# A change to a kernel

A Trainium2 kernel in raw Bass. Each change is traced through the code before it is run; then its result is given, and at the end why.

## The inputs

From the reference program:

~~~python
kernel_name = 'mk_seq_postln_d1_jaxref_r8_c7cab3'
_drawn_inputs = setup_inputs
def setup_inputs(seed: int=0):
    np.random.seed(seed)
    _w = jnp.asarray
    def _L0_attn_setup():
        import jax, jax.numpy as jnp
        import numpy as np
        B, S, D = (2, 256, 512)
        NH, NKV = (32, 8)
        HD = D // NH
        N_REP = NH // NKV
        key = jax.random.key(seed)
        ks = jax.random.split(key, 5)
        scale = 0.02
        return {'x': jax.random.normal(ks[0], (B, S, D), dtype=jnp.float32), 'wq': jax.random.normal(ks[1], (D, NH * HD), dtype=jnp.float32) * scale, 'wk': jax.random.normal(ks[2], (D, NKV * HD), dtype=jnp.float32) * scale, 'wv': jax.random.normal(ks[3], (D, NKV * HD), dtype=jnp.float32) * scale, 'wo': jax.random.normal(ks[4], (NH * HD, D), dtype=jnp.float32) * scale}
    _L0_attn_in = _L0_attn_setup()
    def _L0_ffn_setup():
        import jax, jax.numpy as jnp
        import numpy as np
        DIM = 512
        INTER = 1792
        SPARSITY = 32
        RANK = 16
        key = jax.random.key(seed)
        ks = jax.random.split(key, 5)
        B, T = (32, 1)
        x = jax.random.normal(ks[0], (B, T, DIM), dtype=jnp.float32)
        c1_w = jax.random.normal(ks[1], (RANK, DIM), dtype=jnp.float32) * (1.0 / np.sqrt(DIM))
        c2_w = jax.random.normal(ks[2], (INTER, RANK), dtype=jnp.float32) * (1.0 / np.sqrt(RANK))
        w1 = jax.random.normal(ks[3], (INTER, DIM), dtype=jnp.float32) * (1.0 / np.sqrt(DIM))
        w2t = jax.random.normal(ks[4], (INTER, DIM), dtype=jnp.float32) * (1.0 / np.sqrt(INTER))
        return {'x': x, 'c1_w': c1_w, 'c2_w': c2_w, 'w1': w1, 'w2t': w2t}
    _L0_ffn_in = _L0_ffn_setup()
    _d = {'L0_attn_x': _L0_attn_in['x'], 'L0_attn_wq': _L0_attn_in['wq'], 'L0_attn_wk': _L0_attn_in['wk'], 'L0_attn_wv': _L0_attn_in['wv'], 'L0_attn_wo': _L0_attn_in['wo'], 'L0_ffn_c1_w': _L0_ffn_in['c1_w'], 'L0_ffn_c2_w': _L0_ffn_in['c2_w'], 'L0_ffn_w1': _L0_ffn_in['w1'], 'L0_ffn_w2t': _L0_ffn_in['w2t']}
    _x0 = _d['L0_attn_x']
    _d['L0_attn_x'] = jax.random.normal(jax.random.fold_in(jax.random.key(seed), 1), (4, 512, 512), dtype=_x0.dtype)
    del _x0
    return _d
def setup_inputs(seed=0):
    import zlib
    import numpy as np
    out = dict(_drawn_inputs(seed))
    spreads = {}
    factors = {'L0_attn_wq': 6.906, 'L0_attn_wk': 6.764, 'L0_attn_wv': 3.314, 'L0_attn_wo': 3.225}
    for name, (base, spread) in spreads.items():
        noise = np.random.default_rng([zlib.crc32(name.encode()), seed]).standard_normal(out[name].shape)
        drawn = base * np.exp(spread * noise) if base else spread * noise
        out[name] = jnp.asarray(drawn.astype(out[name].dtype))
    for name, factor in factors.items():
        out[name] = (out[name] * factor).astype(out[name].dtype)
    return out
~~~

## The kernel

This version passes the check below. Parts that the changes do not touch are left out, as marked.

~~~python
import concourse.bass as bass
from concourse import mybir
from contextlib import ExitStack
F32 = mybir.dt.float32
F32R = mybir.dt.float32r
BF16 = mybir.dt.bfloat16
ALU = mybir.AluOpType
ACT = mybir.ActivationFunctionType
AX = mybir.AxisListType
P = 128
NB = 4
S = 512
D = 512
NH, NKV = 32, 8
HD = D // NH
REP = NH // NKV
KT = D // P
TT = S // P
KV = NKV * HD
INTER, BLK, RANK = 1792, 32, 16
MT = INTER // P
CH = 448
NC = INTER // CH
EPS = 1e-5
DMA = 16
STACK = 3 * HD
SHIFT = STACK
ROWS = STACK + 2
VW = 2 * HD
VG = NKV // 2
Q_UNIT = 2 * 2 * HD * 2 * S
K_UNIT = STACK * S
V_HALF = P * TT * VG * VW
SUMS = P * S
NU = NB * NKV
def _scratch(nc, name, n):
    return nc.dram_tensor(name, (n,), F32, kind="Internal").ap()
def _projection_memory(nc):
    with ExitStack() as ctx:
        sb = lambda name, shape, dt=F32: ctx.enter_context(nc.sbuf_tensor(name, shape, dt))
        WQ = D + 2 * KV
        return dict(
            w_raw=sb("w_raw", [P, KT, WQ]), w_h=sb("w_h", [P, KT, WQ], F32R), w_l=sb("w_l", [P, KT, WQ], F32R),
            x_raw=[sb(f"x_raw{j}", [P, KT, S]) for j in range(2)],
            x_h=[sb(f"x_h{j}", [P, KT, S], F32R) for j in range(2)],
            x_l=[sb(f"x_l{j}", [P, KT, S], F32R) for j in range(2)],
            wo_raw=sb("wo_raw", [P, REP, D]), c1_raw=sb("c1_raw", [P, KT, 80]), c2_raw=sb("c2_raw", [80, INTER]),
            parts=[sb(f"parts{j}", [P, 2, S], F32R) for j in range(3)],
            v_rows=sb("v_rows", [P, S]), v_new=sb("v_new", [P, TT, NKV, VW]))
def _attend(nc, x, xT, w_qkv, wo, c1, c2, w1, dram, x1, projection, keep):
    qs, ks, vs, sums, rden = dram
    w1_h, w1_l, c1_h, c1_l, c2_s, ident, xt_h, xt_l, u, wo_h, wo_l = keep
    w_raw, w_h, w_l, x_raw, x_h, x_l, wo_raw, c1_raw, c2_raw, parts, v_rows, v_new = projection.values()
    att_h, att_l = xt_h[1], xt_l[1]
    QR = 4
    TASKS = REP + 2
    LAST = NB * TASKS
    FRONT = LAST - TASKS
    FIRST_MAXIMA = FRONT - 8
    with ExitStack() as ctx:
        sb = lambda name, shape, dt=F32: ctx.enter_context(nc.sbuf_tensor(name, shape, dt))
        sem = lambda name: ctx.enter_context(nc.semaphore(name))
        sems = lambda name, n: [sem(f"{name}{j}") for j in range(n)]
        ps = lambda name, shape: ctx.enter_context(nc.psum_tensor(name, shape, F32))
# ... lines 65 to 82 left out
        ps_x = ps("ps_x", [P, S])
        bank = [(*ps_st, ps_pv)[i % 3] if i < FRONT else ps_x for i in range(LAST)]
        w_in, w_high, w_split = sems("w_in", KT), sem("w_high"), sem("w_split")
        xt_in, x_high, x_split = [sems(f"xt_in{j}_", KT) for j in range(2)], sem("x_high"), sem("x_split")
        projected, high_out, evacuated = sem("projected"), sem("high_out"), sem("evacuated")
        v_copied, v_turned = sem("v_copied"), sem("v_turned")
        ones_set, part_out, v_out = sem("ones_set"), sems("part_out", 3), sem("v_out")
        pre_in, pre_zero, pre = sem("pre_in"), sem("pre_zero"), sem("pre")
        unit_in, v_in, shift_in = sems("unit_in", QR), sems("v_in", 2), sems("shift_in", QR)
        max_mm, max_red = sem("max_mm"), sem("max_red")
# ... lines 93 to 105 left out
        LOADS = 6
        SHIFT_TASK = 3
        NEXT_X = {(0, TASKS - 1): 2, (2, 3): 3}
        LATE_AT = ((0, -1), (0, 2), (1, 0), (1, 2), (2, 0), (2, 2))
        WO_AT = ((5, 0), (5, 2), (6, 0), (6, 2))
        HIGH_AT = ((3, 2), (3, 3), (4, 0), (4, 1))
        block = ctx.enter_context(nc.Block())
        def parts_out(m, j):
            return sum(2 if i % (REP + 1) == REP else 1 for i in range(m) if i % 3 == j)
        def maxima_at(b, s):
            at = 2 * (TASKS * b + s - FIRST_MAXIMA)
            end = 16 if TASKS * b + s == FRONT - 1 else at + 2
            return [divmod(i, 8) for i in range(at, end) if i >= 0]
        def score_bank(n, r):
            return ps_max[r % 2][:, 1] if n >= NU - 2 and r >= 2 else ps_st[r % 2][:]
        def in_sbuf(b, s):
            return TASKS * b + (s + 1 if s > 1 or b == NB - 1 else 2 - s)
        def projections_done(eng):
            eng.wait_ge(evacuated, LAST)
            for j in range(3):
                eng.wait_ge(part_out[j], DMA * parts_out(NB * (REP + 1), j))
            eng.wait_ge(v_out, 2 * DMA * NB)
            eng.wait_ge(pre, 6)
        @block.sync
        def _(sp):
            def load_x(b, k):
                if b >= 2:
                    sp.wait_ge(x_split, KT * (b - 1))
                sp.dma_start(x_raw[b % 2][:, k], xT[b, k * P:(k + 1) * P]).then_inc(xt_in[b % 2][k], DMA)
            def store_projection(b, s):
                sp.wait_ge(evacuated, in_sbuf(b, s))
# ... lines 137 to 145 left out
                if s < REP:
                    dst = qs[b * NKV * Q_UNIT:(b + 1) * NKV * Q_UNIT].rearrange(
                        "(p a s j t) -> a j p s t", p=P, a=2, s=2, j=2)[s % 2, s // 2]
                    sp.dma_start(dst, src).then_inc(part_out[j], DMA)
                else:
                    dst = ks[b * NKV * K_UNIT:(b + 1) * NKV * K_UNIT].rearrange("(p s t) -> p s t", p=P, s=3)
                    sp.dma_start(dst[:, 0], src[:, 0]).then_inc(part_out[j], DMA)
# ... lines 153 to 168 left out
                        sp.dma_start(dst.bitcast(F32), src).then_inc(unit_in[j], DMA)
            def load_v(f):
                if f >= 2:
                    sp.wait_ge(pv_done, TT * VG * (f - 1))
                sp.wait_ge(v_out, 2 * DMA * (f // 2 + 1))
                sp.dma_start(v[f % 2][:].rearrange("p k g c -> p (k g c)"),
                             vs[f * V_HALF:(f + 1) * V_HALF].rearrange("(p c) -> p c", p=P)).then_inc(v_in[f % 2], DMA)
            def send_shift(n):
                sp.wait_ge(shift_ready, n + 1)
                for a in range(2):
                    sp.dma_start(q[n % QR][64 * a + SHIFT:64 * a + SHIFT + 2].bitcast(F32),
                                 shift[n % 2][4 * a:4 * a + 4].bitcast(F32)
                                 ).then_inc(shift_in[n % QR], DMA)
            def store_unit(n):
                sp.wait_ge(stage_ready, n + 1)
                sp.dma_start(sums[n * SUMS:(n + 1) * SUMS].rearrange("(p t) -> p t", p=P), stage[n % 2][:]
                             ).then_inc(stage_out[n % 2], DMA)
            def load_sums(n):
                b, g = n // NKV, n % NKV
                if g == 0 and b:
                    sp.wait_ge(att_split, REP * b)
                sp.wait_ge(stage_out[n % 2], DMA * (n // 2 + 1))
                src = sums[n * SUMS:(n + 1) * SUMS].rearrange("(r h d t) -> h d r t", r=REP, h=2, d=HD)
                sp.dma_start(att[HD * g:HD * (g + 1)], src[0]).then_inc(sums_in, DMA)
                sp.dma_start(den[HD * g:HD * (g + 1)], src[1, 0].rearrange("r (n t) -> r n t", t=P)
                             ).then_inc(sums_in, DMA)
            def spread_reciprocals(b):
                at = b * NH * S
                sp.wait_ge(inverted, b + 1)
                sp.dma_start(rden[at:at + NH * S].rearrange("(p t) -> p t", p=P), inv_den[:]).then_inc(rden_out, DMA)
                sp.wait_ge(rden_out, DMA * (b + 1))
                sp.dma_start(inv[:].rearrange("p r t -> p (r t)"),
                             rden[at:at + NH * S].rearrange("(g o t) -> g o t", g=NKV, o=1).broadcast_to(
                                 [NKV, HD, REP * S])).then_inc(inv_in, DMA)
            def load_residual(b, t):
                i = b * TT + t
                if i >= 2:
                    sp.wait_ge(y_ready, i - 1)
                sp.dma_start(x_sb[i % 2][:], x[i * P * D:(i + 1) * P * D].rearrange("(p d) -> p d", p=P)
                             ).then_inc(x_in[i % 2], DMA)
            def store_x1(b):
                sp.wait_ge(x1_ready, TT * (b + 1))
                sp.dma_start(x1[b * S * D:(b + 1) * S * D].rearrange("(t p d) -> p t d", t=TT, p=P),
                             y[:]).then_inc(x1_out, DMA)
            def load_f(t):
                if t < 2:
                    sp.wait_ge(y_ready, TT * (NB - 1))
                    sp.wait_ge(x1_out, DMA)
                else:
                    sp.wait_ge(turned_mm, t - 1)
                sp.dma_start(x_sb[t % 2][:], x1[t * P * D:(t + 1) * P * D].rearrange("(p d) -> p d", p=P)
                             ).then_inc(f_in[t % 2], DMA)
            for k in range(KT):
                load_x(0, k)
                sp.dma_start(w_raw[:, k], w_qkv[k * P:(k + 1) * P]).then_inc(w_in[k], DMA)
            for k in range(KT):
                load_x(1, k)
            for k in range(KT):
                load_x(2, k)
            for b in range(NB - 1):
                for s in range(TASKS):
                    store_projection(b, s)
                    if b == NB - 2 and s == SHIFT_TASK:
                        send_shift(0)
                    if b == 1 and s in (1, 3):
                        load_unit(1 + (1, 3).index(s))
                if b == 0:
                    load_unit(0)
                if b == 1:
                    load_v(0)
                    load_v(1)
                    for k in range(KT):
                        load_x(3, k)
            for n in range(NU):
                b, g = n // NKV, n % NKV
                if n == NU - 1:
                    load_f(0)
                    load_f(1)
                if n:
                    store_unit(n - 1)
                if n + 3 < NU:
                    load_unit(n + 3)
                if g % VG == 1 and 1 < n // VG + 1 < 2 * NB:
                    load_v(n // VG + 1)
                if n + 1 < NU:
                    send_shift(n + 1)
                for t in range(TT):
                    if b and WO_AT[t][0] == g + 1:
                        load_residual(b - 1, t)
                if n == NU - 1:
                    load_f(2)
                    load_f(3)
                for t in range(TASKS):
                    if not b and LATE_AT[t][0] == g:
                        store_projection(NB - 1, t)
                if n == 4:
                    projections_done(sp)
                for i in {2: (), 3: (), 4: (n - 4, n - 3, n - 2)}.get(g, (n - 2,)):
                    if 0 <= i < NU - NKV:
                        load_sums(i)
                if b and g == 2:
                    spread_reciprocals(b - 1)
                if b > 1 and g == 0:
                    store_x1(b - 2)
            store_unit(NU - 1)
            store_x1(NB - 2)
            for j in range(2):
                sp.wait_ge(stage_out[j], NU // 2 * DMA)
            sp.wait_ge(x1_out, (NB - 1) * DMA)
        @block.gpsimd
        def _(pool):
            nc.gpsimd.memset(neg_half[:], -0.5).then_inc(powers_set, 1)
            nc.gpsimd.memset(c1_raw[:], 0.0).then_inc(pre_zero, 1)
            nc.gpsimd.memset(c2_raw[:], 0.0).then_inc(pre_zero, 1)
            pool.dma_start(wo_raw[:], wo.rearrange("(r p) n -> p r n", p=P)).then_inc(pre_in, DMA)
            pool.wait_ge(pre_zero, 2)
            for n in range(3):
                pool.dma_start(c1_raw[:, :, 32 * n:32 * n + RANK],
                               c1.rearrange("(k p) n -> p k n", p=P)).then_inc(pre_in, DMA)
                pool.dma_start(c2_raw[32 * n:32 * n + RANK, :], c2).then_inc(pre_in, DMA)
            pool.wait_ge(pre_in, 7 * DMA)
            nc.gpsimd.tensor_copy(wo_h[:], wo_raw[:]).then_inc(pre, 1)
            nc.gpsimd.tensor_copy(c1_h[:], c1_raw[:]).then_inc(pre, 1)
            nc.gpsimd.tensor_copy(c2_s[:], c2_raw[:]).then_inc(pre, 1)
            pool.wait_ge(pre, 3)
            nc.gpsimd.tensor_tensor(wo_l[:], wo_raw[:], wo_h[:].bitcast(F32), ALU.subtract).then_inc(pre, 1)
            nc.gpsimd.tensor_tensor(c1_l[:], c1_raw[:], c1_h[:].bitcast(F32), ALU.subtract).then_inc(pre, 1)
            pool.wait_ge(pre, 5)
            nc.gpsimd.tensor_tensor(c2_s[64:80], c2_raw[64:80], c2_s[64:80].bitcast(F32),
                                    ALU.subtract).then_inc(pre, 1)
            w1_v = w1.rearrange("(k p) n -> p k n", p=P)
            projections_done(pool)
            def load_w1(i):
                if i >= 2:
                    pool.wait_ge(w1_low, i - 1)
                pool.dma_start(w1_raw[i % 2][:], w1_v[:, i // NC, (i % NC) * CH:(i % NC + 1) * CH]
                               ).then_inc(w1_in[i % 2], DMA)
            load_w1(0)
            for i in range(KT * NC):
                if i + 1 < KT * NC:
                    load_w1(i + 1)
                k, c = i // NC, i % NC
                pool.wait_ge(w1_in[i % 2], DMA * (i // 2 + 1))
                nc.gpsimd.tensor_copy(w1_h[:, k, c * CH:(c + 1) * CH], w1_raw[i % 2][:]).then_inc(w1_high, 1)
                pool.wait_ge(w1_high, i + 1)
                nc.gpsimd.tensor_tensor(w1_l[:, k, c * CH:(c + 1) * CH], w1_raw[i % 2][:],
                                        w1_h[:, k, c * CH:(c + 1) * CH].bitcast(F32),
                                        ALU.subtract).then_inc(w1_low, 1)
            pool.wait_ge(powers_set, 1)
            for b in range(NB - 1):
                pool.wait_ge(inv_in, DMA * (b + 1))
                for r in range(REP):
                    nc.gpsimd.tensor_tensor(att[:, r], att[:, r], inv[:, r], ALU.mult).then_inc(att_scaled, 1)
                for r in range(REP):
                    pool.wait_ge(att_high, REP * b + r + 1)
                    nc.gpsimd.tensor_tensor(att_l[:, r], att[:, r], att_h[:, r].bitcast(F32), ALU.subtract
                                            ).then_inc(att_split, 1)
                pool.wait_ge(var_ready, b + 1)
                nc.gpsimd.tensor_tensor(rstd[:], var[:], neg_half[:], ALU.pow).then_inc(rstd_ready, 1)
        @block.scalar
        def _(act):
            def high_x(b, k):
                act.wait_ge(xt_in[b % 2][k], DMA * (b // 2 + 1))
                if b >= 2 and k == 0:
                    act.wait_ge(projected, TASKS * (b - 1))
                nc.scalar.activation(x_h[b % 2][:, k], x_raw[b % 2][:, k], ACT.Copy).then_inc(x_high, 1)
            def copy_v(b):
                act.wait_ge(projected, TASKS * b + 1)
                if b:
                    act.wait_ge(v_turned, b)
                nc.scalar.activation(v_rows[:], bank[TASKS * b][:], ACT.Copy).then_inc(v_copied, 1)
            def high_projection(b, s):
                i = TASKS * b + s
                m = (REP + 1) * b + s - 1
                act.wait_ge(projected, i + 1)
                if m >= 3:
                    act.wait_ge(part_out[m % 3], DMA * parts_out(m, m % 3))
                nc.scalar.activation(parts[m % 3][:, 0], bank[i][:], ACT.Copy).then_inc(high_out, 1)
            def turn_shift(n):
                act.wait_ge(max_turned, n + 1)
                if n >= 2:
                    act.wait_ge(shift_in[(n - 2) % QR], 2 * DMA * ((n - 2) // QR + 1))
                nc.scalar.activation(shift[n % 2][:], ps_x[0:8], ACT.Copy).then_inc(shift_ready, 1)
            def take_sums(n):
                act.wait_ge(pv_done, TT * (n + 1))
                if n >= 2:
                    act.wait_ge(stage_out[n % 2], DMA * (n // 2))
                nc.scalar.activation(stage[n % 2][:], ps_pv[:], ACT.Copy).then_inc(stage_ready, 1)
            def high_att(b, r):
                act.wait_ge(att_scaled, REP * b + r + 1)
                if b and r == 0:
                    act.wait_ge(wo_done, TT * b)
                nc.scalar.activation(att_h[:, r], att[:, r], ACT.Copy).then_inc(att_high, 1)
            for k in range(KT):
                high_x(0, k)
                act.wait_ge(w_in[k], DMA)
                nc.scalar.activation(w_h[:, k], w_raw[:, k], ACT.Copy).then_inc(w_high, 1)
            for k in range(KT):
                high_x(1, k)
            for b in range(NB - 1):
                copy_v(b)
                for s in range(1, TASKS):
                    high_projection(b, s)
                    if b == NB - 2 and s == SHIFT_TASK:
                        turn_shift(0)
                    if (b, s) in NEXT_X:
                        for k in range(KT):
                            high_x(NEXT_X[b, s], k)
            copy_v(NB - 1)
            for n in range(NU):
                b, g = n // NKV, n % NKV
                for kt in range(TT):
                    for r in range(REP):
                        i = (n * TT + kt) * REP + r
                        if r == 2 and not b and (g, kt) in LATE_AT[1:]:
                            high_projection(NB - 1, LATE_AT.index((g, kt)))
                        act.wait_ge(st_mm, i + 1)
                        if r == 0 and n * TT + kt >= 2:
                            act.wait_ge(pv_done, n * TT + kt - 1)
                        nc.scalar.activation(probs[kt % 2][:, r], score_bank(n, r), ACT.Exp,
                                             scale=float(HD) ** -0.5).then_inc(exp_done, 1)
                        if b and r == 2 and (g, kt) in HIGH_AT:
                            high_att(b - 1, HIGH_AT.index((g, kt)))
                    if kt == 0:
                        if n:
                            take_sums(n - 1)
                    if kt == 1 and n + 1 < NU:
                        turn_shift(n + 1)
            take_sums(NU - 1)
        @block.vector
        def _(dve):
            def low_x(b, k):
                dve.wait_ge(x_high, KT * b + k + 1)
                nc.vector.tensor_tensor(x_l[b % 2][:, k], x_raw[b % 2][:, k], x_h[b % 2][:, k].bitcast(F32),
                                        ALU.subtract).then_inc(x_split, 1)
            def row_max(n, i):
                dve.wait_ge(max_mm, 8 * n + i + 1)
                if n and i == 0:
                    dve.wait_ge(max_split, n)
                nc.vector.tensor_reduce(neg_max[:, i // 2, :, i % 2], ps_max[i % 2][:], AX.X, ALU.max,
                                        negate=True).then_inc(max_red, 1)
            def split_max(n):
                dve.wait_ge(max_red, 8 * (n + 1))
                if n:
                    dve.wait_ge(max_turned, n)
                nc.vector.tensor_copy(max_parts[:, :, :, 0], neg_max[:]).then_inc(max_high, 1)
                dve.wait_ge(max_high, n + 1)
                nc.vector.tensor_tensor(max_parts[:, :, :, 1], neg_max[:], max_parts[:, :, :, 0].bitcast(F32),
                                        ALU.subtract).then_inc(max_split, 1)
            def invert(b):
                dve.wait_ge(sums_in, 2 * DMA * NKV * (b + 1))
                if b:
                    dve.wait_ge(rden_out, DMA * b)
                nc.vector.reciprocal(inv_den[:], den[:]).then_inc(inverted, 1)
            def add_tile(b, t):
                i = b * TT + t
                dve.wait_ge(wo_done, i + 1)
                dve.wait_ge(x_in[i % 2], DMA * (i // 2 + 1))
                if b and t == 0:
                    dve.wait_ge(x1_out, DMA * b)
                nc.vector.tensor_tensor(y[:, t], ps_x[:], x_sb[i % 2][:], ALU.add).then_inc(y_ready, 1)
                dve.wait_ge(y_ready, i + 1)
                nc.vector.bn_stats(stats[:, t], y[:, t]).then_inc(stat_done, 1)
                dve.wait_ge(stat_done, i + 1)
                nc.vector.bn_aggr(mv[:, t], stats[:, t]).then_inc(aggr_done, 1)
            def variance(b):
                dve.wait_ge(aggr_done, TT * (b + 1))
                nc.vector.tensor_scalar(var[:], mv[:, :, 1], EPS, None, ALU.add).then_inc(var_ready, 1)
            def norm(b, t):
                dve.wait_ge(rstd_ready, b + 1)
                nc.vector.tensor_scalar(y[:, t], y[:, t], mv[:, t, 0:1], rstd[:, t:t + 1],
                                        ALU.subtract, ALU.mult).then_inc(x1_ready, 1)
            def evacuate(b, s):
                i = TASKS * b + s
                if s:
                    m = (REP + 1) * b + s - 1
                    dve.wait_ge(high_out, m + 1)
                    nc.vector.tensor_tensor(parts[m % 3][:, 1], bank[i][:], parts[m % 3][:, 0].bitcast(F32),
                                            ALU.subtract).then_inc(evacuated, 1)
                else:
                    dve.wait_ge(v_turned, b + 1)
                    if b:
                        dve.wait_ge(v_out, 2 * DMA * b)
                    nc.vector.tensor_copy(v_new[:, :, :, 0:HD],
                                          ps_x[:].rearrange("p (k g d) -> p k g d", k=TT, g=NKV)
                                          ).then_inc(evacuated, 1)
            for j in range(QR):
                for a in range(2):
                    nc.vector.memset(k_[j][64 * a + 32:64 * a + 64].bitcast(F32), 1.0).then_inc(ones_set, 1)
            nc.vector.memset(v_new[:, :, :, HD:VW], 1.0).then_inc(ones_set, 1)
            for k in range(KT):
                low_x(0, k)
                dve.wait_ge(w_high, k + 1)
                nc.vector.tensor_tensor(w_l[:, k], w_raw[:, k], w_h[:, k].bitcast(F32),
                                        ALU.subtract).then_inc(w_split, 1)
            for k in range(KT):
                low_x(1, k)
            for b in range(NB - 1):
                for s in range(TASKS):
                    if s < 2:
                        evacuate(b, 1 - s)
                    else:
                        evacuate(b, s)
                    for n, i in maxima_at(b, s):
                        row_max(n, i)
                        if (n, i) == (0, 7):
                            split_max(0)
                    if (b, s) in NEXT_X:
                        for k in range(KT):
                            low_x(NEXT_X[b, s], k)
            split_max(1)
            for n in range(NU):
                b, g = n // NKV, n % NKV
                if n + 2 < NU:
                    for i in range(8):
                        row_max(n + 2, i)
                        if not b and i % 2 == 0 and (g, i // 2) in LATE_AT[1:]:
                            evacuate(NB - 1, LATE_AT.index((g, i // 2)))
                        if not b and i % 2 == 0 and (g, i // 2 - 1) == LATE_AT[0]:
                            evacuate(NB - 1, 0)
                        if b and (g, i) == (2, 0):
                            invert(b - 1)
                        if b and i % 2 == 0 and (g, i // 2) in WO_AT:
                            add_tile(b - 1, WO_AT.index((g, i // 2)))
                        if b and g == 7 and i >= 4:
                            norm(b - 1, i - 4)
                    split_max(n + 2)
                if b and g == 6:
                    if n + 2 >= NU:
                        for t in range(2, TT):
                            add_tile(b - 1, t)
                    variance(b - 1)
                if n == NU - 1:
                    for t in range(TT):
                        norm(b - 1, t)
            for t in range(TT):
                dst = [part[0][:, :, t * P:(t + 1) * P] for part in (xt_h, xt_l)]
                src = ps_max[t % 2][:, 0].rearrange("p (k t) -> p k t", k=KT)
                dve.wait_ge(turned_mm, t + 1)
                nc.vector.tensor_copy(dst[0], src).then_inc(turned_high, 1)
                dve.wait_ge(turned_high, t + 1)
                nc.vector.tensor_tensor(dst[1], src, dst[0].bitcast(F32), ALU.subtract).then_inc(turned, 1)
            dve.wait_ge(turned_mm, TT + 1)
            nc.vector.tensor_copy(u[:], ps_max[0][0:80, 0]).then_inc(turned_high, 1)
            dve.wait_ge(turned_high, TT + 1)
            nc.vector.tensor_tensor(u[32:32 + RANK], ps_max[0][32:32 + RANK, 0],
                                    u[32:32 + RANK].bitcast(F32), ALU.subtract).then_inc(turned, 1)
        @block.tensor
        def _(pe):
            def project(b, s):
                i = TASKS * b + s
                xs, ws = (x_h, x_h, x_l), (w_h, w_l, w_h)
                if i >= 3:
                    pe.wait_ge(evacuated, i - 2 if i < FRONT else i)
                at = (s - 1) * P if s else D + KV
                for k in range(KT):
                    if s == 0:
                        pe.wait_ge(x_split, KT * b + k + 1)
                        if b == 0:
                            pe.wait_ge(w_split, k + 1)
                    for n in range(3):
                        last = nc.tensor.matmul(bank[i][:], ws[n][:, k, at:at + P], xs[n][b % 2][:, k],
                                                start=(k == 0 and n == 0), stop=(k == KT - 1 and n == 2))
                last.then_inc(projected, 1)
            def turn_v(b):
                pe.wait_ge(v_copied, b + 1)
                if 0 < b < NB - 1:
                    pe.wait_ge(evacuated, in_sbuf(b - 1, 0))
                for t in range(TT):
                    last = nc.tensor.transpose(ps_x[:, t * P:(t + 1) * P], v_rows[:, t * P:(t + 1) * P], ident[:])
                last.then_inc(v_turned, 1)
            def scores(n, i, a):
                if n >= NU:
                    return
                if a == 0:
                    if i == 0:
                        pe.wait_ge(unit_in[n % QR], LOADS * DMA * (n // QR + 1))
                    if 8 * n + i >= 2:
                        pe.wait_ge(max_red, 8 * n + i - 1)
                t, j = i // 2, i % 2
                mm = nc.tensor.matmul(ps_max[i % 2][:, a], q[n % QR][64 * a:64 * a + STACK, j, t * P:(t + 1) * P],
                                      k_[n % QR][64 * a:64 * a + STACK, :], start=True, stop=True)
                if a == 1:
                    mm.then_inc(max_mm, 1)
            def turn_max(n):
                pe.wait_ge(max_split, n + 1)
                b, g = (n - 1) // NKV, (n - 1) % NKV
                tiles = TT * (b - 1) + sum(at <= (g, 1) for at in WO_AT)
                if tiles > 0:
                    pe.wait_ge(y_ready, tiles)
                elif n == 0:
                    pe.wait_ge(evacuated, in_sbuf(NB - 2, 0))
                else:
                    pe.wait_ge(evacuated, FRONT + sum(at <= (n - 1, 1) for at in LATE_AT))
                if n >= 1:
                    pe.wait_ge(shift_ready, n)
                for t in range(TT):
                    last = nc.tensor.transpose(ps_x[0:8, t * P:(t + 1) * P],
                                               max_parts[:, t].rearrange("p a h j -> p (a h j)").bitcast(F32), ident[:])
                last.then_inc(max_turned, 1)
            def scores_t(n, kt, r):
                i = (n * TT + kt) * REP + r
                if kt == 0 and r == 0:
                    pe.wait_ge(shift_in[n % QR], 2 * DMA * (n // QR + 1))
                if i < 2:
                    pe.wait_ge(evacuated, FRONT - 2 + i)
                elif n < NU - 2 or (n, kt) == (NU - 2, 0):
                    pe.wait_ge(exp_done, i - 1)
                    if r == 2 and n == NU - 2:
                        pe.wait_ge(max_red, 8 * NU)
                else:
                    pe.wait_ge(exp_done, i - 3)
                a, j = r % 2, r // 2
                nc.tensor.matmul(score_bank(n, r), k_[n % QR][64 * a:64 * a + ROWS, kt * P:(kt + 1) * P],
                                 q[n % QR][64 * a:64 * a + ROWS, j, :], start=True, stop=True).then_inc(st_mm, 1)
            def weigh(n, kt):
                f, g = n // VG, n % VG
                pe.wait_ge(exp_done, (n * TT + kt + 1) * REP)
                if kt == 0 and n:
                    pe.wait_ge(stage_ready, n)
                elif kt == 0:
                    pe.wait_ge(evacuated, FRONT)
                if kt == 0 and g == 0:
                    pe.wait_ge(v_in[f % 2], DMA * (f // 2 + 1))
                for r in range(REP):
                    last = nc.tensor.matmul(ps_pv[32 * r:32 * r + VW], v[f % 2][:, kt, g], probs[kt % 2][:, r],
                                            start=(kt == 0), stop=(kt == TT - 1))
                last.then_inc(pv_done, 1)
            def project_out(b, t, turns):
                i = b * TT + t
                if t == 0:
                    pe.wait_ge(att_split, REP * (b + 1))
                    if b == 0:
                        pe.wait_ge(pre, 6)
                if i:
                    pe.wait_ge(y_ready, i)
                pe.wait_ge(shift_ready, turns)
                for r in range(REP):
                    for n, (a, w) in enumerate(((att_h, wo_h), (att_h, wo_l), (att_l, wo_h))):
                        last = nc.tensor.matmul(ps_x[:], a[:, r, t * P:(t + 1) * P], w[:, r],
                                                start=(r == 0 and n == 0), stop=(r == REP - 1 and n == 2))
                last.then_inc(wo_done, 1)
            def turn_x(t):
                pe.wait_ge(f_in[t % 2], DMA * (t // 2 + 1))
                if t >= 2:
                    pe.wait_ge(turned, t - 1)
                elif t == 0:
                    pe.wait_ge(max_red, 8 * NU)
                for k in range(KT):
                    last = nc.tensor.transpose(ps_max[t % 2][:, 0, k * P:(k + 1) * P], x_sb[t % 2][:, k * P:(k + 1) * P],
                                               ident[:])
                last.then_inc(turned_mm, 1)
# ... lines 621 to 666 left out
def _feed_forward(nc, x, x1, out, w2, sums, rden, keep, ident16, first):
    w1_h, w1_l, c1_h, c1_l, c2_s, ident, xt_h, xt_l, u, wo_h, wo_l = keep
    att_h, att_l = xt_h[1], xt_l[1]
    U = TT
    W2_OWN = MT - REP
    marks = lambda c, t: TT + 1 + c * TT + t
    with ExitStack() as ctx:
        sb = lambda name, shape, dt=F32: ctx.enter_context(nc.sbuf_tensor(name, shape, dt))
        sem = lambda name: ctx.enter_context(nc.semaphore(name))
        ps = lambda name, shape, dt=F32: ctx.enter_context(nc.psum_tensor(name, shape, dt))
# ... lines 677 to 713 left out
        def slot_steps(b, m):
# ... lines 715 to 720 left out
            if b == 0:
                ahead = {9: (0, 1), 10: (2, 3), 11: (U, marks(0, 0)), 12: (marks(0, 1), marks(0, 2)),
                         13: (marks(0, 3),)}
                if 4 <= m < 4 + TT:
                    out.append(("wo", NB - 1, m - 4))
            else:
                ahead = {2: (0,), 3: (1,), 4: (2,), 5: (3,), **late}
            if b < NB - 1:
                out += [("prep", b + 1, s) for s in ahead.get(m, ())]
            return out
        ORDER = [("prep", 0, marks(0, t)) for t in range(TT)]
        ORDER += [step for b in range(NB) for m in range(MT) for step in slot_steps(b, m)]
        def w2_tile(own, late, m):
            return own[:, m] if m < W2_OWN else late[:, m - W2_OWN]
        def number(b, s, kind="prep"):
            return ORDER.index((kind, b, s)) if (kind, b, s) in ORDER else -1
        def halves(n):
            return sum(step[0] == "prep" for step in ORDER[:n + 1])
        @block.sync
        def _(sp):
            def load_x(b, t):
                i = b * TT + t
                if i >= TT + 2:
                    bb, tt = divmod(i - 2, TT)
                    sp.wait_ge(prep_mm, number(bb, tt) + 1)
                sp.dma_start(x_sb[t % 2][:], x1[i * P * D:(i + 1) * P * D].rearrange("(p d) -> p d", p=P)
                             ).then_inc(x_in[t % 2], DMA)
            def load_w2(m):
                if m >= 2:
                    sp.wait_ge(w2_low, m - 1)
                sp.dma_start(w2_raw[m % 2][:], w2[m * P:(m + 1) * P]).then_inc(w2_in[m % 2], DMA)
            def load_y(round_, src):
                if round_ > 1:
                    sp.wait_ge(out_sent, DMA * (round_ - 1))
                elif round_:
                    sp.wait_ge(x1_out, DMA)
                else:
                    sp.wait_ge(att_split, REP)
                sp.dma_start(y[:], src.rearrange("(t p d) -> p t d", t=TT, p=P)).then_inc(y_in, DMA)
            def store(round_, dst, done):
                sp.wait_ge(out_ready, TT * (round_ + 1))
                sp.dma_start(dst.rearrange("(t p d) -> p t d", t=TT, p=P), y[:]).then_inc(done, DMA)
# ... lines 763 to 778 left out
            for b in range(NB):
                for m in range(MT):
                    if b == 0 and m == 2:
                        load_y(0, flat(x, NB - 1))
                    at = 7 if b == 0 else 0
                    if b + 1 < NB and at <= m < at + TT:
                        load_x(b + 1, m - at)
# ... lines 786 to 799 left out
            sp.wait_ge(out_sent, (NB - 1 + TT) * DMA)
        @block.gpsimd
        def _(pool):
            nc.gpsimd.memset(neg_half[:], -0.5).then_inc(half_set, 1)
            def low_w2(m):
                pool.wait_ge(w2_high, m + 1)
                nc.gpsimd.tensor_tensor(w2_tile(w2_l, wo_l, m), w2_raw[m % 2][:],
                                        w2_tile(w2_h, wo_h, m).bitcast(F32), ALU.subtract).then_inc(w2_low, 1)
            def low_g(b, m):
                i = b * MT + m
                pool.wait_ge(g_high, i + 1)
                if i >= 2:
                    pool.wait_ge(out_mm, i - 1)
                nc.gpsimd.tensor_tensor(g_l[m % 2][:], picked[m % 2][:], g_h[m % 2][:].bitcast(F32),
                                        ALU.subtract).then_inc(g_ready, 1)
            def root(round_):
                pool.wait_ge(var_ready, round_ + 1)
                nc.gpsimd.tensor_tensor(rstd[:], var[:], neg_half[:], ALU.pow).then_inc(rstd_ready, 1)
            pool.wait_ge(half_set, 1)
            low_w2(0)
            for b in range(NB):
                for m in range(MT):
                    low_g(b, m)
                    if b == 0 and m + 1 < MT:
                        low_w2(m + 1)
                    if m == (1 if b else 8):
                        root(b)
            root(NB)
        @block.scalar
        def _(act):
            def turn(b, m):
                i = b * MT + m
                act.wait_ge(mask_turned, i + 1)
                if i >= 2:
                    act.wait_ge(z_done, i - 1)
                nc.scalar.activation(mask_t[m % 2][:], ps_t[:], ACT.Copy).then_inc(mask_t_ready, 1)
            def relu(b, m):
                i = b * MT + m
                act.wait_ge(h_done, i + 1)
                if i >= 2:
                    act.wait_ge(picked_ready, i - 1)
                nc.scalar.activation(act_r[m % 2][:], ps_h[:], ACT.Relu).then_inc(relu_ready, 1)
            def high_g(b, m):
                i = b * MT + m
                act.wait_ge(picked_ready, i + 1)
                if i >= 2:
                    act.wait_ge(out_mm, i - 1)
                nc.scalar.activation(g_h[m % 2][:], picked[m % 2][:], ACT.Copy).then_inc(g_high, 1)
            def high_w2(m):
                act.wait_ge(w2_in[m % 2], DMA * (m // 2 + 1))
                if m == W2_OWN - REP:
                    act.wait_ge(att_scaled, REP)
                if m == W2_OWN:
                    act.wait_ge(prep_mm, number(NB - 1, TT - 1, "wo") + 1)
                nc.scalar.activation(w2_tile(w2_h, wo_h, m), w2_raw[m % 2][:], ACT.Copy).then_inc(w2_high, 1)
# ... lines 855 to 869 left out
        def _(dve):
            def step(kind, b, s, bank):
# ... lines 872 to 881 left out
                if s < TT:
# ... lines 883 to 889 left out
                    dve.wait_ge(prep_half, half)
                    nc.vector.tensor_tensor(dst[1], src, dst[0].bitcast(F32), ALU.subtract).then_inc(prep_done, 1)
                elif s == U:
                    nc.vector.tensor_copy(u[:], bank[0:80]).then_inc(prep_half, 1)
                    dve.wait_ge(prep_half, half)
                    nc.vector.tensor_tensor(u[32:32 + RANK], bank[32:32 + RANK],
                                            u[32:32 + RANK].bitcast(F32), ALU.subtract).then_inc(prep_done, 1)
                else:
                    c, t = divmod(s - TT - 1, TT)
                    src = bank[:, 0:CH].rearrange("p (n k) -> p n k", k=BLK)
# ... lines 900 to 907 left out
            def pick(b, m):
                i = b * MT + m
                dve.wait_ge(z_done, i + 1)
                dve.wait_ge(relu_ready, i + 1)
                if i >= 2:
                    dve.wait_ge(g_ready, i - 1)
                nc.vector.scalar_tensor_tensor(picked[m % 2][:], ps_z[:], 1.0, act_r[m % 2][:], ALU.is_equal,
                                               ALU.mult).then_inc(picked_ready, 1)
            def add(b):
                dve.wait_ge(y_in, DMA * (b + 2))
                dve.wait_ge(out_mm, MT * (b + 1))
                for t in range(TT):
                    nc.vector.tensor_tensor(y[:, t], ps_out[t][:], y[:, t], ALU.add).then_inc(y_ready, 1)
            def statistics(b):
                for t in range(TT):
                    dve.wait_ge(y_ready, TT * b + t + 1)
                    nc.vector.bn_stats(stats[:, t], y[:, t]).then_inc(stat_done, 1)
                variance(b + 1)
            def variance(round_):
                for t in range(TT):
                    dve.wait_ge(stat_done, TT * round_ + t + 1)
                    nc.vector.bn_aggr(mv[:, t], stats[:, t]).then_inc(aggr_done, 1)
                dve.wait_ge(aggr_done, TT * (round_ + 1))
                nc.vector.tensor_scalar(var[:], mv[:, :, 1], EPS, None, ALU.add).then_inc(var_ready, 1)
            def norm(round_):
                dve.wait_ge(rstd_ready, round_ + 1)
                for t in range(TT):
                    nc.vector.tensor_scalar(y[:, t], y[:, t], mv[:, t, 0:1], rstd[:, t:t + 1],
                                            ALU.subtract, ALU.mult).then_inc(out_ready, 1)
            for t in range(TT):
                step("prep", 0, marks(0, t), (ps_prep, ps_z)[t % 2])
# ... lines 939 to 941 left out
            for b in range(NB):
                for m in range(MT):
# ... lines 944 to 960 left out
                    if (b, m) == (0, 2):
                        for r in range(REP):
                            dve.wait_ge(att_high, r + 1)
                            nc.vector.tensor_tensor(att_l[:, r], y[:, r], att_h[:, r].bitcast(F32), ALU.subtract
                                                    ).then_inc(att_split, 1)
                    if (b, m) == (0, 8):
# ... lines 967 to 978 left out
        def _(pe):
            def step(kind, b, s, bank, banks=1):
# ... lines 981 to 995 left out
                elif s == U:
                    pe.wait_ge(prep_done, n)
                    for k in range(KT):
                        for i, (c, xx) in enumerate(((c1_h, xt_h), (c1_l, xt_h), (c1_h, xt_l))):
                            last = nc.tensor.matmul(bank[0:80], c[:, k], xx[b % 2][:, k],
                                                    start=(k == 0 and i == 0), stop=(k == KT - 1 and i == 2))
                else:
                    c, t = divmod(s - TT - 1, TT)
                    if b:
# ... lines 1005 to 1008 left out
            def turn_mask(b, m):
                i = b * MT + m
                pe.wait_ge(prep_done, number(b, marks(-(-(m + 1) * P // CH) - 1, TT - 1)) + 1)
                if i:
                    pe.wait_ge(mask_t_ready, i)
                for t in range(TT):
                    last = nc.tensor.transpose(ps_t[:, t * P:(t + 1) * P], mask[:, t, m * P:(m + 1) * P], ident16[:])
                last.then_inc(mask_turned, 1)
# ... lines 1017 to 1029 left out
            def first_marks(b, m):
                i = b * MT + m
                pe.wait_ge(mask_t_ready, i + 1)
                if i:
                    pe.wait_ge(picked_ready, i)
                nc.tensor.matmul(ps_z[:], first[:], mask_t[m % 2][:], start=True, stop=True).then_inc(z_done, 1)
# ... lines 1036 to 1077 left out
def _constants(nc, ident, ident16, first):
    with ExitStack() as ctx:
        step = ctx.enter_context(nc.semaphore("const_step"))
        ones = ctx.enter_context(nc.sbuf_tensor("const_f", [P, P], F32))
        block = ctx.enter_context(nc.Block())
        @block.gpsimd
        def _(pool):
            nc.gpsimd.memset(ident[:], 0.0).then_inc(step, 1)
            nc.gpsimd.memset(ones[:], 0.0).then_inc(step, 1)
            pool.wait_ge(step, 2)
            nc.gpsimd.affine_select(out=ident[:], in_=ident[:], compare_op=ALU.not_equal, fill=1.0, base=0,
                                    pattern=[[-1, P]], channel_multiplier=1).then_inc(step, 1)
            nc.gpsimd.affine_select(out=ones[:], in_=ones[:], compare_op=ALU.is_ge, fill=-2.0, base=0,
                                    pattern=[[-1, P]], channel_multiplier=1).then_inc(step, 1)
            pool.wait_ge(step, 4)
            nc.gpsimd.affine_select(out=ones[:].rearrange("p (n k) -> p n k", k=BLK),
                                    in_=ones[:].rearrange("p (n k) -> p n k", k=BLK), compare_op=ALU.is_ge,
                                    fill=0.0, base=0, pattern=[[-BLK, P // BLK], [0, BLK]],
                                    channel_multiplier=1).then_inc(step, 1)
            pool.wait_ge(step, 5)
            nc.gpsimd.affine_select(out=ones[:], in_=ones[:], compare_op=ALU.not_equal, fill=1.0, base=0,
                                    pattern=[[-1, P]], channel_multiplier=1).then_inc(step, 1)
            pool.wait_ge(step, 6)
            nc.gpsimd.tensor_copy(ident16[:], ident[:]).then_inc(step, 1)
            nc.gpsimd.tensor_copy(first[:], ones[:]).then_inc(step, 1)
def build(nc, x, xT, w_qkv, wo, c1, c2, w1, w2, out):
    dram = (_scratch(nc, "q_stacks", NU * Q_UNIT), _scratch(nc, "k_stacks", NU * K_UNIT),
# ... lines 1105 to 1107 left out
    with ExitStack() as ctx:
        sb = lambda name, shape, dt=F32: ctx.enter_context(nc.sbuf_tensor(name, shape, dt))
# ... lines 1110 to 1124 left out
def kernel(L0_attn_x, L0_attn_wq, L0_attn_wk, L0_attn_wv, L0_attn_wo, L0_ffn_c1_w, L0_ffn_c2_w, L0_ffn_w1,
# ... lines 1126 to 1140 left out
    args = [nc.dram_tensor(name, a.shape, mybir.dt.from_np(a.dtype), kind="ExternalInput").ap()
            for name, a in arrays.items()]
    out = nc.dram_tensor("out", (NB * S * D,), F32, kind="ExternalOutput").ap()
# ... lines 1144 to 1147 left out
~~~

## The check

Each version is built for the chip and then run in the instruction-level simulator with its race detector on. The run must end, and the outputs must be finite and agree with the reference within bounds. A version can fail by a data race, a semaphore race, a deadlock, NaN or inf, wrong values, a read of memory that it has not written, or a refusal by the build. The simulator fills memory that was never written with NaN and refuses most reads of bytes that still belong to an earlier tile. The race detector takes semaphore waits and drains, with what follows from them, as order. Queue order serves between TensorE's matmuls and transposes, except in the row-tile case below; on another engine it does not order a compute instruction's write after an earlier compute instruction's read, whatever the distance. It also counts as data races, when nothing orders them, two engines on one PSUM bank and 32-partition quadrant, reads included; two matmuls from different row tiles of one tiling mode into one bank and quadrant; and two Pool instructions in which different Q7 cores both read or both write the same 16 partitions, the cores being counted from each operand's start partition. A wait on an engine's compute instruction covers its earlier compute instructions. Most reads of SBUF or PSUM bytes last written under another tensor's name are refused, padding included.

## Change 1, to the kernel above

~~~diff
--- before.py
+++ after.py
@@ -296,6 +296,11 @@
             pool.wait_ge(pre, 5)
             nc.gpsimd.tensor_tensor(c2_s[64:80], c2_raw[64:80], c2_s[64:80].bitcast(F32),
                                     ALU.subtract).then_inc(pre, 1)
+            pool.wait_ge(x_split, KT * (NB - 1))
+            for k in range(KT):
+                pool.wait_ge(x_high, KT * (NB - 1) + k + 1)
+                nc.gpsimd.tensor_tensor(x_l[(NB - 1) % 2][:, k], x_raw[(NB - 1) % 2][:, k],
+                                        x_h[(NB - 1) % 2][:, k].bitcast(F32), ALU.subtract).then_inc(x_split, 1)
             w1_v = w1.rearrange("(k p) n -> p k n", p=P)
             projections_done(pool)
             def load_w1(i):
@@ -465,17 +470,17 @@
                 low_x(1, k)
             for b in range(NB - 1):
                 for s in range(TASKS):
-                    if s < 2:
-                        evacuate(b, 1 - s)
-                    else:
+                    if s:
                         evacuate(b, s)
+                    if s == 1:
+                        evacuate(b, 0)
                     for n, i in maxima_at(b, s):
                         row_max(n, i)
                         if (n, i) == (0, 7):
                             split_max(0)
-                    if (b, s) in NEXT_X:
-                        for k in range(KT):
-                            low_x(NEXT_X[b, s], k)
+                if b == 0:
+                    for k in range(KT):
+                        low_x(2, k)
             split_max(1)
             for n in range(NU):
                 b, g = n // NKV, n % NKV
~~~

### Trace

1. The hunks.
- Hunk 1 (GpSimd): after the `c2_s[64:80]` subtract, adds `pool.wait_ge(x_split, 12)` and four subtracts writing `x_l[1][:, k]` from `x_raw[1]` and `x_h[1]`. Each waits `x_high >= 13 + k` and increments `x_split`.
- Hunk 2a (VectorE): `evacuate` for s = 0 and 1 is regrouped; touches `evacuated`, `parts`, `v_new`, `bank`, `ps_x`.
- Hunk 2b (VectorE): the `NEXT_X` lows go. `low_x(2, k)` runs after the s loop of b = 0, and `low_x(3, k)` leaves VectorE.

Constants: KT = 4, REP = 4, TASKS = 6, LAST = 24, FRONT = 18, FIRST_MAXIMA = 10.

2. Hunk 2a, order of evacuations. Before: s=0 gave evacuate(b,1), s=1 gave evacuate(b,0). After: s=0 gives none, s=1 gives evacuate(b,1) then evacuate(b,0). The sequence per batch stays 1, 0, 2, 3, 4, 5, so the counts of `in_sbuf` name the same instructions. What moves is evacuate(b,1) against `maxima_at(b, 0)`: `at` = 2(6b − 10) is −20 for b=0 and −8 for b=1, both empty. For b=2 it is 4, giving row_max(0,4) and (0,5), which now come before evacuate(2,1), the 13th evacuation.

3. Does row_max(0,4) or (0,5) need that evacuation through TensorE? row_max(0,5) waits `max_mm >= 6`. scores(0,5) waits `max_red >= 4`, given at (1,5). If TensorE places these scores after project(2,0), i=12, that projection waits `evacuated >= 10`, already met in batch 1. project(2,1) waits 11 and project(2,2) waits 12, also batch 1 counts. Only project(2,3) waits 13. TensorE's main loop, `load_unit` and part of `store_projection` are left out. In the old order row_max(0,4) stood ahead of evacuate(2,0) and evacuate(2,2), so those scores cannot follow anything that needs count 14. Among printed lines, the waiters on exactly 13 are project(2,3) and the store of (2,1). No cycle is shown.

4. Banks for the same move. row_max reads `ps_max` and writes `neg_max`. evacuate(2,1) reads `bank[13]` = `ps_st[1]` and writes `parts[1][:, 1]` (m = 10). These are different tensors, and each instruction keeps its own waits (`max_mm`, `high_out`). The TensorE overwrite of `ps_st[1]` at i=16 waits `evacuated >= 14`, which covers count 13.

5. Hunk 2b, `low_x(2, k)`. The old key was (0, TASKS − 1) = (0,5), the last s of b=0, with `maxima_at(0,5)` empty. The new place is the same point in the queue. It still waits `x_high >= 9 + k`, and ScalarE's high_x(2,0) waits `projected >= 6`, which orders the write of `x_l[0]` after batch 0's matmul reads.

6. `x_split` with two engines. VectorE gives counts 1 to 4 (batch 0), 5 to 8 (batch 1), 9 to 12 (batch 2), and nothing more. GpSimd increments only after `pool.wait_ge(x_split, KT * (NB - 1))` = 12. Can any wait be met by a mixture? A count up to 12 can only come from VectorE, since GpSimd is held until 12. Counts 13 to 16 can only come from GpSimd. The waits are SP's 4 (load_x(2)) and 8 (load_x(3)), and TensorE's 4b + k + 1, which is 13 to 16 for b=3. The new wait makes each value unique.

7. Within GpSimd, count 13 + k must mean chunk k. The Trainium skill, "GPSIMD Engine Reference", says each core runs its instructions in strict order on its own 16 partitions, and an instruction completes only when all eight cores are done. All three operands start at partition 0 and span 128, so every core finishes chunk k before chunk k+1. The check also lets a wait on an engine's compute instruction cover its earlier compute instructions. So project(3,0)'s wait covers chunk k.

8. Reads of the new subtracts. `x_h[1][:, k]` is written by high_x(3,k), the (13+k)th `x_high` increment (4 + 4 + 4 before it); the wait is 12 + k + 1, running 13 to 16. `x_raw[1][:, k]` is written by load_x(3,k). high_x waits `xt_in[1][k] >= 32`, each k having its own semaphore, so the wait on `x_high` carries the landing. No later load writes `x_raw[1]`.

9. The write of `x_l[1]`. Earlier accesses are VectorE's low_x(1,k), counts 5 to 8, covered by the wait on 12, and batch 1's matmuls, tasks 6 to 11. Could GpSimd overwrite while those still read? high_x(3,0) has `act.wait_ge(projected, TASKS * (b - 1))` = 12, and GpSimd's first subtract waits on that activation's increment. Chunks 1 to 3 wait on later ScalarE activations issued behind the same wait. That line closes it.

10. Legality and neighbours. All operands are SBUF, which GpSimd needs. The form, F32R output with an F32 input and a bitcast input, start partitions equal, is an ordinary elementwise subtract of [128, 512]. The earlier GpSimd instruction touches `c2_s` and `c2_raw` at partitions 64 to 79. The same page warns that consecutive Pool instructions are no barrier between cores. Counted from the start partition, that instruction puts core 0 on partitions 64 to 79, while the new ones put core 4 there, for reads and writes alike. No wait on `pre >= 6` stands on GpSimd before the new lines; `projections_done(pool)` comes after them.

11. Is that pair ordered another way? The sixth `pre` increment is waited for in `projections_done` and in project_out(0,0), both later than high_x(3). The new waits, `x_split` 12 and `x_high` 13, come from VectorE and ScalarE, whose printed lines before those increments never wait on `pre`. Their chains run through `projected`, `evacuated`, `part_out` and `xt_in`; SP reaches `projections_done` only at n = 4. So the `c2_s[64:80]` subtract and the first new subtract are unordered, with different cores on partitions 64 to 79. The check names exactly this: different Q7 cores both reading or both writing the same 16 partitions. In the old code the next Pool compute followed `projections_done`, whose last line is `eng.wait_ge(pre, 6)`. The insertion lands ahead of that wait.

12. Liveness. GpSimd has issued all six `pre` increments before it blocks. high_x(3) at ScalarE's (2,3) needs load_x(3), which waits `x_split >= 8`; none of it depends on the new counts. project(3,0) then gets 13 to 16. The removed VectorE waits on `x_high` 13 to 16 guarded only the moved subtracts. Reuse of projection memory follows `evacuated >= 24`, which follows the batch 3 matmuls.

13. Weighing. Semaphore counts, values and liveness close. The open fault is step 11, an unordered pair of Pool instructions on partitions 64 to 79 under different cores, present on every schedule. The doubt is whether the rule needs shared bytes; as worded it names partitions only. A data race report is expected.

Verdict before the run: it fails with a data race (chance of passing: 35 in 100).

### Result

The version failed with a data race.

~~~text
RaceCondition: Serialization hazard (Pool instruction with Q7 core 0 reading SBUF partitions 64-79 then Pool instruction with Q7 core 4 reading SBUF partitions 64-79): the earlier instruction is Pool instruction #30 and engine Pool is only synchronized with Pool instructions through #29 when the current instruction issues; two Q7 cores both reading, or both writing, the same 16 SBUF partitions at the same time can corrupt data and hang the Pool engine (seen on trn2 hardware). Make the Pool engine wait for the earlier instruction's completion before it issues the current one.
Earlier instruction:
I-738 :  PL TensorTensor wait:S[pre]>=5 out=[dt.float32r@c2_s_set+114688:[[1792, 16], [1, 1792]]] in=[dt.float32@c2_raw_set+114688:[[1792, 16], [1, 1792]], dt.float32@c2_s_set+114688:[[1792, 16], [1, 1792]]] op=AluOpType.subtract  update:S[pre]++1
Current instruction:
I-741 :  PL TensorTensor wait:S[x_high]>=13 out=[dt.float32r@x_l1_set:[[2048, 128], [1, 512]]] in=[dt.float32@x_raw1_set:[[2048, 128], [1, 512]], dt.float32@x_h1_set:[[2048, 128], [1, 512]]] op=AluOpType.subtract  update:S[x_split]++1
~~~

## Trying a fix

Step 11 found this fault. Pool #30, the `c2_s[64:80]` subtract (I-738), gives `pre` its sixth count; I-741 waits only `x_high` 13, after `x_split`, so Pool is known through #29. A `pre` wait for 6 before the added loop supplies the missing completion.

~~~diff
--- before.py
+++ after.py
@@ -297,4 +297,5 @@
             nc.gpsimd.tensor_tensor(c2_s[64:80], c2_raw[64:80], c2_s[64:80].bitcast(F32),
                                     ALU.subtract).then_inc(pre, 1)
+            pool.wait_ge(pre, 6)
             pool.wait_ge(x_split, KT * (NB - 1))
             for k in range(KT):
~~~

`pre` has exactly six increments, all issued by GpSimd before the new wait, so it can be met and it covers instruction #30. The four moved subtracts use the same cores on the same partitions, and later Pool compute follows `projections_done`. Counts and liveness stay as traced. The remaining risk is a second fault in left-out lines, such as reuse of projection memory or the order of the early score matmuls; it looks small. Chance of passing: 88 in 100.

The patched version passed the check.

The run confirms the repair: with `pool.wait_ge(pre, 6)` ahead of the loop no race is reported, in the simulator only, as the patched version was not run on a chip. The patch cures the fault and keeps both parts of the change. It gives up only the overlap of the `c2_s[64:80]` subtract with the first new one. The wait could equally stand just after the `x_split` wait.

## Why change 1 failed

The deciding rule comes from the check and the message: two unordered Pool instructions may not have different Q7 cores both read, or both write, the same 16 partitions, even where the tensors share no bytes. Before the change, `projections_done(pool)`, which ends with `eng.wait_ge(pre, 6)`, stood between the `c2_s[64:80]` subtract and the next Pool compute. The message says that such a pair can corrupt data and hang the Pool engine, as seen on trn2 hardware.

The trace in hindsight. The forecast was right. Steps 10 and 11 decided it, and they hold. The result settles step 13's doubt: shared bytes are not needed, since the pair touches `c2_s`/`c2_raw` against `x_l1`/`x_raw1`/`x_h1`. Steps 3, 11 and 12 rested partly on left-out lines (TensorE's main loop, `load_unit`, part of `store_projection`). The message confirms step 11, and the patched version, with the same counts and order otherwise, passed in the simulator, which supports steps 3, 6 and 12 there.

To carry over. When a GpSimd instruction is inserted, compare its operands' start partitions with those of the GpSimd instructions around it that no wait orders against it. Where different Q7 cores both read, or both write, the same 16 partitions, check that GpSimd waits for the earlier instruction's completion, directly or through other waits, before it issues the later one, even if the tensors differ.
